# Vector-engine schedule for the first-layer GCN sums: count-unit widening interleaved with the early block ends

A Trainium2 kernel in raw Bass, reviewed for correctness before it was run.

## The reference

~~~python
import numpy as np
import jax
import jax.numpy as jnp
def _softmax(x, axis=-1):
    return jax.nn.softmax(x, axis=axis)
def _gelu(x):
    return jax.nn.gelu(x, approximate=True)
def _silu(x):
    return jax.nn.silu(x)
def _sigmoid(x):
    return jax.nn.sigmoid(x)
def _layernorm(x, axis=-1, eps=1e-05):
    m = jnp.mean(x, axis=axis, keepdims=True)
    v = jnp.var(x, axis=axis, keepdims=True)
    return (x - m) / jnp.sqrt(v + eps)
def _scatter_add(tgt, idx, src, axis=0):
    return tgt.at[idx].add(src)
def _segment_sum(src, seg, n):
    return jax.ops.segment_sum(src, seg, n)
kernel_name = 'mk_gnn_resnorm_d2_gnn_r32_d59480'
def setup_inputs(seed: int=0):
    np.random.seed(seed)
    _w = jnp.asarray
    def _rec_inputs():
        import jax
        import jax.numpy as jnp
        _gk = jax.random.key(seed)
        x = -0.000202 + 1 * jax.random.normal(jax.random.fold_in(_gk, 1), (3125, 128), jnp.float32)
        src = jax.random.randint(jax.random.fold_in(_gk, 2), (100000,), 0, 3125, jnp.int32)
        dst = jax.random.randint(jax.random.fold_in(_gk, 3), (100000,), 0, 3125, jnp.int32)
        _o = jnp.argsort(dst, stable=True)
        src = src[_o]
        dst = dst[_o]
        edge_type_8 = jax.random.randint(jax.random.fold_in(_gk, 12), (100000,), 0, 8, jnp.int32)
        return (x, src, dst, edge_type_8)
    x, src, dst, edge_type_8 = _rec_inputs()
    def _L0_gnn_setup():
        import jax, jax.numpy as jnp
        import numpy as np
        N = 50000
        E = 25000
        DIN, DH, DOUT, DCTX = (128, 128, 128, 64)
        def gcn_conv(x, src, dst, W, b):
            n = x.shape[0]
            h = x @ W
            loop = jnp.arange(n, dtype=src.dtype)
            s = jnp.concatenate([src, loop])
            d = jnp.concatenate([dst, loop])
            deg = jax.ops.segment_sum(jnp.ones(s.shape, h.dtype), d, num_segments=n)
            dinv = jax.lax.rsqrt(jnp.maximum(deg, 1.0))
            norm = dinv[s] * dinv[d]
            msgs = h[s] * norm[:, None]
            return jax.ops.segment_sum(msgs, d, num_segments=n) + b
        key = jax.random.key(seed)
        ks = jax.random.split(key, 8)
        x = jax.random.normal(ks[0], (N, DIN), jnp.float32)
        edge_index = jax.random.randint(ks[1], (2, E), 0, N, dtype=jnp.int64)
        ctx = jax.random.normal(ks[2], (1, DCTX), jnp.float32)
        init = lambda k, shp, fan: jax.random.normal(k, shp, jnp.float32) / np.sqrt(fan).astype(np.float32)
        W1 = init(ks[3], (DIN, DH), DIN)
        b1 = jnp.zeros((DH,), jnp.float32)
        W2 = init(ks[4], (DH, DOUT), DH)
        b2 = jnp.zeros((DOUT,), jnp.float32)
        Wg = init(ks[5], (DCTX, DOUT), DCTX)
        bg = jnp.zeros((DOUT,), jnp.float32)
        Wb = init(ks[6], (DCTX, DOUT), DCTX)
        return {'x': x, 'ctx': ctx, 'W1': W1, 'b1': b1, 'W2': W2, 'b2': b2, 'Wg': Wg, 'bg': bg, 'Wb': Wb, 'edge_index': edge_index}
    _L0_gnn_all = _L0_gnn_setup()
    _L0_gnn_in = {k: v for k, v in _L0_gnn_all.items() if k in ('ctx', 'W1', 'b1', 'W2', 'b2', 'Wg', 'bg', 'Wb')}
    del _L0_gnn_all
    def _L1_gnn_setup():
        import jax, jax.numpy as jnp
        import numpy as np
        N_ENT = 3125
        def _rgcn_layer(x, W, SW, b, src, dst, rel):
            xt = jnp.einsum('nd,rde->rne', x, W)
            msg = xt[rel, src]
            agg = jax.ops.segment_sum(msg, dst, num_segments=x.shape[0])
            return jax.nn.relu(agg + x @ SW + b)
        key = jax.random.key(seed)
        ks = jax.random.split(key, 8)
        d, R, E = (128, 8, 18750)
        scale = 1.0 / np.sqrt(d)
        return {'entity_emb': jax.random.normal(ks[0], (N_ENT, d), dtype=jnp.float32), 'w1': jax.random.normal(ks[1], (R, d, d), dtype=jnp.float32) * scale, 'sl1': jax.random.normal(ks[2], (d, d), dtype=jnp.float32) * scale, 'b1': jnp.zeros((d,), dtype=jnp.float32), 'w2': jax.random.normal(ks[3], (R, d, d), dtype=jnp.float32) * scale, 'sl2': jax.random.normal(ks[4], (d, d), dtype=jnp.float32) * scale, 'b2': jnp.zeros((d,), dtype=jnp.float32), 'edge_index': jax.random.randint(ks[5], (2, E), 0, N_ENT, dtype=jnp.int64), 'edge_type': jax.random.randint(ks[6], (E,), 0, R, dtype=jnp.int64)}
    _L1_gnn_all = _L1_gnn_setup()
    _L1_gnn_in = {k: v for k, v in _L1_gnn_all.items() if k in ('w1', 'sl1', 'b1', 'w2', 'sl2', 'b2')}
    del _L1_gnn_all
    return {'x': x, 'src': src, 'dst': dst, 'edge_type_8': edge_type_8, 'L0_gnn_ctx': _L0_gnn_in['ctx'], 'L0_gnn_W1': _L0_gnn_in['W1'], 'L0_gnn_b1': _L0_gnn_in['b1'], 'L0_gnn_W2': _L0_gnn_in['W2'], 'L0_gnn_b2': _L0_gnn_in['b2'], 'L0_gnn_Wg': _L0_gnn_in['Wg'], 'L0_gnn_bg': _L0_gnn_in['bg'], 'L0_gnn_Wb': _L0_gnn_in['Wb'], 'L1_gnn_w1': _L1_gnn_in['w1'], 'L1_gnn_sl1': _L1_gnn_in['sl1'], 'L1_gnn_b1': _L1_gnn_in['b1'], 'L1_gnn_w2': _L1_gnn_in['w2'], 'L1_gnn_sl2': _L1_gnn_in['sl2'], 'L1_gnn_b2': _L1_gnn_in['b2']}
def reference(x, src, dst, edge_type_8, L0_gnn_ctx, L0_gnn_W1, L0_gnn_b1, L0_gnn_W2, L0_gnn_b2, L0_gnn_Wg, L0_gnn_bg, L0_gnn_Wb, L1_gnn_w1, L1_gnn_sl1, L1_gnn_b1, L1_gnn_w2, L1_gnn_sl2, L1_gnn_b2):
    import jax
    import jax.numpy as jnp
    def _L0_gnn_ref(x, ctx, W1, b1, W2, b2, Wg, bg, Wb, edge_index):
        import jax, jax.numpy as jnp
        import numpy as np
        N = 50000
        E = 25000
        DIN, DH, DOUT, DCTX = (128, 128, 128, 64)
        def gcn_conv(x, src, dst, W, b):
            n = x.shape[0]
            h = x @ W
            loop = jnp.arange(n, dtype=src.dtype)
            s = jnp.concatenate([src, loop])
            d = jnp.concatenate([dst, loop])
            deg = jax.ops.segment_sum(jnp.ones(s.shape, h.dtype), d, num_segments=n)
            dinv = jax.lax.rsqrt(jnp.maximum(deg, 1.0))
            norm = dinv[s] * dinv[d]
            msgs = h[s] * norm[:, None]
            return jax.ops.segment_sum(msgs, d, num_segments=n) + b
        src, dst = (edge_index[0], edge_index[1])
        gate = jax.nn.sigmoid(ctx @ Wg + bg)
        bias = ctx @ Wb
        h = jax.nn.leaky_relu(gcn_conv(x, src, dst, W1, b1), negative_slope=0.2)
        out = gcn_conv(h, src, dst, W2, b2)
        return out * gate + bias
    def _L1_gnn_ref(entity_emb, w1, sl1, b1, w2, sl2, b2, edge_index, edge_type):
        import jax, jax.numpy as jnp
        import numpy as np
        N_ENT = 3125
        def _rgcn_layer(x, W, SW, b, src, dst, rel):
            xt = jnp.einsum('nd,rde->rne', x, W)
            msg = xt[rel, src]
            agg = jax.ops.segment_sum(msg, dst, num_segments=x.shape[0])
            return jax.nn.relu(agg + x @ SW + b)
        src, dst = (edge_index[0], edge_index[1])
        x = _rgcn_layer(entity_emb, w1, sl1, b1, src, dst, edge_type)
        x = _rgcn_layer(x, w2, sl2, b2, src, dst, edge_type)
        return x
    edge_index = jnp.stack([src, dst])
    x = _layernorm(x + _L0_gnn_ref(x, L0_gnn_ctx, L0_gnn_W1, L0_gnn_b1, L0_gnn_W2, L0_gnn_b2, L0_gnn_Wg, L0_gnn_bg, L0_gnn_Wb, edge_index), axis=-1)
    x = _layernorm(x + _L1_gnn_ref(x, L1_gnn_w1, L1_gnn_sl1, L1_gnn_b1, L1_gnn_w2, L1_gnn_sl2, L1_gnn_b2, edge_index, edge_type_8), axis=-1)
    return x
_drawn_inputs = setup_inputs
def setup_inputs(seed=0):
    import zlib
    import numpy as np
    out = dict(_drawn_inputs(seed))
    spreads = {'L0_gnn_b1': (0.0, 0.287),
     'L0_gnn_b2': (0.0, 0.1),
     'L0_gnn_bg': (0.0, 0.8),
     'L1_gnn_b1': (0.0, 0.708),
     'L1_gnn_b2': (0.0, 2.0)}
    factors = {'L0_gnn_W1': 8.0, 'L0_gnn_Wg': 3.507}
    for name, (base, spread) in spreads.items():
        noise = np.random.default_rng([zlib.crc32(name.encode()), seed]).standard_normal(out[name].shape)
        drawn = base * np.exp(spread * noise) if base else spread * noise
        out[name] = jnp.asarray(drawn.astype(out[name].dtype))
    for name, factor in factors.items():
        out[name] = (out[name] * factor).astype(out[name].dtype)
    return out
~~~

## The kernel before

This version passed the check below.

Parts that the change does not touch are left out, as marked.

~~~python
import concourse.bass as bass
from concourse import mybir
from contextlib import ExitStack
N_NODES, D, R, CTX = 3125, 128, 8, 64
E = 100000
P = 128
TILES = -(-N_NODES // P)
NP = TILES * P
LAST = N_NODES - (TILES - 1) * P
BATCH = 1024
CH = BATCH // P
NB = -(-E // BATCH)
TAIL = E - (NB - 1) * BATCH
FULL = 96
CHUNKS = -(-E // P)
W = 64
PASSES = NP // W
NO_NODE = 8191
LN_EPS = 1e-5
SLOPE = 0.2
BANK = 512
NBLK = -(-NP // BANK)
EARLY_SUMS = 4
BLOCK_ORDER = ((1, 2, 3, 4, NBLK - 1, NBLK - 2, 0), (0, NBLK - 2, *range(1, NBLK - 2), NBLK - 1))
BLOCK_BUFFER = ((1, 0, 1, 0, 0, 1, 0), (0, 1, 0, 1, 0, 1, 0))
FEATURES_AFTER = {4: (0, 1), 5: (2, 3, 4), 6: (5,)}
EDGES_AFTER = {4: (0, 1, 2), 5: (3, 4, 5), 6: (6, 7)}
PAIR = 2
GROUPS = -(-NP // (PAIR * P))
STRIPS = GROUPS * P
GKEYS = PAIR * TILES
CELLS = CH * GKEYS
UNITS = NP // (PAIR * CH)
UNIT_BLOCK = BANK // (PAIR * CH)
PAIRS = UNITS // 2
GROUP_PAIRS = P // (2 * CH)
HOT_RING = 2
PREP_SETS = ((0,), (1, 2), (3, 4, 5, 6), (7, 8, 9, 10, 11, 12))
FIRST_COLS = -(-CHUNKS // P)
EARLY = len(PREP_SETS[0]) * P
HALF = 32
HCOLS = HALF * R
RSTRIP = 2 * PAIR
HSTRIPS = HALF // RSTRIP
RKEYS = R * TILES
RCELLS = PAIR * RKEYS
USED, MADE = 44, 56
LAST_BLOCK = 256
RGROUPS = -(-MADE * HALF // (PAIR * P))
RSTRIPS = RGROUPS * P
REL_TURNS = [range(a, min(a + 4, RGROUPS)) for a in range(0, RGROUPS, 4)]
PER_CHUNK = 4
BACK, WIN = 32, 64
GATHERS, ONEHOTS, HOTS, RINGS = 6, 4, 4, 4
AHEAD = 2
QUAD = 4 * HALF
STAGES3 = 4
CONV = 12
AHEAD_CONV = CONV - 2
LANE = HCOLS // 2
ABOVE = 2.0 ** 8
BELOW = 2.0 ** -1
WIDE2, LEAD2 = 8, 2
WIDE1, LEAD1 = 10, 8
UNIT = PAIR * CH
EARLY_STRIPS, EARLY_FROM = 12, 3
STAGES = 8
TBANKS = 6
FAST_STAGES, FAST_BANKS = 6, 4
WIN_BANK = 6
DST, ROW, SRC, EDGE_ARRAYS = range(4)
EDGE_COLS = NB * CH
STAY = (MADE // 2 - 1, USED // 2 - 1)
PAIR_ORDER3 = [*STAY, *(w - 1 for w in STAY)]
PAIR_ORDER3 += [w for w in range(MADE // 2) if w not in PAIR_ORDER3]
QUAD_ORDER3 = list(dict.fromkeys(w // 2 for w in PAIR_ORDER3))
QUAD_END3 = [max(p for p, w in enumerate(PAIR_ORDER3) if w // 2 == i) for i in QUAD_ORDER3]
SUM_SLOTS3 = (2, 6, 0, 4)
assert NB * BATCH >= E and NB % 2 == 0 and NP % W == 0 and CELLS <= BANK and RCELLS <= BANK
assert NBLK % 2 == 1 and UNITS % 2 == 0
assert USED % 4 == 0 and MADE % 4 == 0 and E // N_NODES * PER_CHUNK == P
assert tuple(g for s in PREP_SETS for g in s) == tuple(range(GROUPS))
assert E % P and PER_CHUNK * (CHUNKS - 1) - BACK + WIN >= N_NODES
def block_width(b):
    return min(BANK, NP - b * BANK)
class Gathers:
    def __init__(self, first_node):
        self.first_node = first_node
        self.first = (first_node - BACK) // PER_CHUNK + 1
        self.slots = -(-(CHUNKS - self.first) // CH)
        whole = NP - LAST_BLOCK
        self.blocks = [(a, min(a + BANK, whole)) for a in range(first_node, whole, BANK)] + [(whole, NP)]
        self.in_slot = [[] for _ in range(self.slots)]
        self.end_slot = []
        self.batch_end = {}
        slot = 0
        for q, (a, b) in enumerate(self.blocks):
            for c in range(self.first, CHUNKS):
                base = PER_CHUNK * c - BACK
                if base + WIN > a and base < b:
                    batch = (c - self.first) // CH
                    slot = max(slot, batch)
                    self.batch_end[batch] = (slot, len(self.in_slot[slot]))
                    self.in_slot[slot].append((c, max(a, base), min(b, base + WIN), q))
            self.end_slot.append(slot)
            slot = min(slot + 1, self.slots - 1)
    def chunks(self, batch):
        first = self.first + CH * batch
        return first, min(CH, CHUNKS - first)
class Made:
    def __init__(self, slots):
        pairs, others = USED // 2, MADE - USED
        self.buffer, self.number, self.made, self.tenant, begin = [0, 1], [0, 1], [2], [None, None], []
        for w in range(pairs):
            begin.append(HSTRIPS * len(self.number))
            own, held = 2 * ((w + 1) % 2), w - 1 if w else None
            places = [own, own + 1]
            last = w + 1 == pairs
            for n in range(others - 2, others) if last else range((others - 2) * w // (pairs - 1), (others - 2) * (w + 1) // (pairs - 1)):
                self.buffer.append(own + n % 2 if last else own)
                self.number.append(USED + n)
                self.tenant.append(held)
                places = [own + 1, own]
            if w + 1 < pairs:
                for place in places:
                    self.tenant.append(held if place not in self.buffer[begin[w] // HSTRIPS:] else None)
                    self.buffer.append(place)
                    self.number.append(2 * (w + 1) + place % 2)
                self.made.append(len(self.number))
        assert len(self.number) == MADE and sorted(self.number) == list(range(MADE))
        n, gap = TILES, 2
        begin.append(max(HSTRIPS * MADE, begin[-1] + 2 * HSTRIPS))
        self.pieces = [[] for _ in range(begin[-1])]
        for w in range(pairs):
            own = begin[w + 1] - begin[w] - (gap if w + 1 == pairs else 0)
            for i in range(own):
                self.pieces[begin[w] + gap + i].append((w, n * i // own, n * (i + 1) // own))
        cost = [max(10, 4 + 5 * sum(b - a for _, a, b in p)) if k >= EARLY_STRIPS else 0 for k, p in enumerate(self.pieces)]
        until = [sum(cost[:k]) for k in range(len(cost) + 1)]
        steps, slots = len(self.pieces), slots - 1
        cuts = [0] + [next(k for k in range(steps + 1) if until[k] * slots >= until[steps] * min(s + 1, slots)) for s in range(1, slots + 1)]
        self.steps = [range(a, b) for a, b in zip(cuts, cuts[1:])] + [range(0)]
        self.quad_slot = [next(s for s, r in enumerate(self.steps) if min(begin[2 * i + 2] + gap, begin[-1]) - 1 in r) for i in range(USED // 4)]
    def stores(self, j):
        return self.buffer[:j].count(self.buffer[j])
def spread_sums(slots):
    n, pairs, sums = TILES, MADE // 2, []
    for s in range(slots):
        a, b = (n + n * (pairs - 1) * min(t, slots - 3) // (slots - 3) for t in (s, s + 1))
        sums.append([(j, max(a - j * n, 0), min(b - j * n, n)) for j in range(pairs) if a < (j + 1) * n and b > j * n])
    quads = [next(s for s, r in enumerate(sums) if (end, n) in [(j, k) for j, _, k in r]) + 1 for end in QUAD_END3]
    return sums, quads
def tile_order(gathers, quad_slots):
    ends = [(s + 1, t) for t, s in enumerate(quad_slots)]
    for (a, b), s in zip(gathers.blocks, gathers.end_slot):
        ends += [(s + 1, t) for t in range(a // P, b // P)]
    at, waiting = {}, sorted(ends)
    for s in range(gathers.slots):
        if waiting and waiting[0][0] <= s:
# ... lines 160 to 174 left out
def gnn_kernel(nc, x, src, dst, rel, ctx_in, W1, b1, W2, b2, Wg, bg, Wb, w1, sl1, rb1, w2, sl2, rb2, out):
    f32, i32, f16, bf16 = mybir.dt.float32, mybir.dt.int32, mybir.dt.float16, mybir.dt.bfloat16
    f32r, u16, u8 = mybir.dt.float32r, mybir.dt.uint16, mybir.dt.uint8
    ALU, ACT, AX = mybir.AluOpType, mybir.ActivationFunctionType, mybir.AxisListType
    table_gcn = nc.dram_tensor("table_gcn", (NP, D), f32).ap()
    tables_rel = [nc.dram_tensor(f"table_rel{n}", (NP * R, D), f32).ap() for n in range(2)]
    rcounts_dram = nc.dram_tensor("rcounts", (MADE, P, TILES * LANE), u16).ap()
    counts_dram = [nc.dram_tensor(f"counts{b}", (P, TILES, block_width(b) // 2), u16).ap() for b in range(NBLK)]
    with ExitStack() as stack:
        place = {}
        def sb(name, shape, dt=f32):
            place[name] = nc.sbuf_base
            return stack.enter_context(nc.sbuf_tensor(name, shape, dt))
        def sb_over(name, shape, dt, under, at=0):
            return nc.alloc_sbuf_tensor_at(name, shape, dt, offset=-(-place[under] // 32) * 32 + at)
        def sem(name):
            return stack.enter_context(nc.semaphore(name))
# ... lines 192 to 237 left out
        BLOCK_WORDS = TILES * BANK // 2
# ... lines 239 to 246 left out
        HALF_COLS = TILES * HCOLS
        hot_mem = sb("hot_mem", [P, HALF_COLS], f16)
        PAIR_COLS = 2 * CH * P
# ... lines 250 to 254 left out
        HALF_WORDS = TILES * LANE
# ... lines 256 to 265 left out
        LOW_TILES = (NP // 2 // D, BATCH // D)
# ... lines 267 to 294 left out
        ps = stack.enter_context(nc.psum_tensor("ps", [P, 8, BANK], f32))
# ... lines 296 to 346 left out
        XG = -(-TILES // 4)
        EDGE_LOADS, W_LOADS = 9, 14
        CTX_BANK, DEG_BANK, KEY_BANK, COUNT_BANK, FAULT_BANK = 4, 4, 6, 7, 5
        TURN_BANK, SPREAD_BANK, FEAT_BANK = 4, 5, 6
        SUM_BANK, QUAD_BANK, ROW_BANK, GATHER_BANK = 4, 5, 6, 7
# ... lines 352 to 369 left out
        RESIDENT = (*range(EARLY_SUMS + 2), NBLK, NBLK + 1)
        loads_until = [len([j for j in range(i + 1) if sum_buffer[j] == sum_buffer[i] and j not in RESIDENT]) for i in range(2 * NBLK)]
        assert all(sum_buffer[i] == sum_block[i] % 2 for i in range(EARLY_SUMS + 2)) and NBLK == 7
        normed_until, fast_rows = [], []
        for b in BLOCK_ORDER[1]:
# ... lines 375 to 379 left out
        def sum_units(i):
            if block_width(sum_block[i]) < BANK:
                return [list(node_tiles(b)) for b in BLOCK_ORDER[0]]
            return [[t] for t in (range(TILES) if i < EARLY_SUMS else tiles_in_order)]
        units1 = [(i, k, tiles) for i in range(2 * NBLK) for k, tiles in enumerate(sum_units(i))]
        units_until = [len([0 for j, _, _ in units1 if j < i]) for i in range(2 * NBLK + 1)]
        def by_dve1(c):
            return units1[c][0] >= EARLY_SUMS and c % 2 == 1
        dve_until = [len([0 for c in range(n) if by_dve1(c)]) for n in range(len(units1) + 1)]
        def widened1(c):
# ... lines 390 to 399 left out
        def wait_to_widen1(eng, c):
            i, k, _ = units1[c]
            if i < EARLY_SUMS:
                eng.wait_ge(units_copied, block_pairs(sum_block[i]))
            elif i not in RESIDENT:
# ... lines 405 to 437 left out
        LOOP_BATCHES = NB * PASSES
        WINDOWS = 4
# ... lines 440 to 446 left out
        TAIL_BANKS = (2, 3, ROW_BANK, 1)
# ... lines 448 to 469 left out
        STARTS_AT, KEYS_AT, RELS_AT, FAULTS_AT, FLAG_AT = {1: 0, 2: 2, 3: 8}, {1: 4, 2: 14, 3: 22}, 25, 23, 24
        KEYS_TURNED, RELS_TURNED = {1: 5, 2: 15, 3: 23}, 26
        GATE_AT, ROOTS_AT, TURN_AT = 20, 23, 27
        LOW_AT = TURN_AT + 7
        def early_products(h):
            n, both = TILES + 1, []
            for i in range(EARLY_SUMS):
                at, pairs = h - block_pairs(sum_block[i]) - 1, UNIT_BLOCK // 2
                if i == 0:
# ... lines 479 to 590 left out
        def _(sp):
# ... lines 592 to 669 left out
            def rest_of(slow):
                if not slow:
                    blocks_stored(sp)
                    for i in range(EARLY_SUMS + 2, NBLK):
                        load_block(i)
                    for s in range(XG + 3):
# ... lines 676 to 794 left out
        def _(act):
# ... lines 796 to 812 left out
            def evacuate_units(h):
                b, at = 2 * h // UNIT_BLOCK, 2 * h % UNIT_BLOCK * PAIR * CH
                if b >= 2 and at == 0:
                    act.wait_ge(counts_stored[b % 2], 16 * (b // 2))
                    if b - 2 in BLOCK_ORDER[0][:EARLY_SUMS]:
                        act.wait_ge(block_summed, BLOCK_ORDER[0].index(b - 2) + 1)
                act.wait_ge(unit_counted, h + 1)
# ... lines 820 to 839 left out
            act_units = [0]
            def widen1_until(end):
                for c in range(act_units[0], min(end, len(units1))):
                    if not by_dve1(c):
# ... lines 844 to 846 left out
            for h in range(PAIRS):
# ... lines 848 to 857 left out
                for g in range(XG):
# ... lines 859 to 861 left out
                    if h == TURN_AT + 4 + g:
                        high_part(g)
                for i in range(EARLY_SUMS):
                    if h == block_pairs(sum_block[i]) + 1 + UNIT_BLOCK // 2:
                        copy_early(i)
                if h:
                    evacuate_units(h - 1)
                early = [units_until[i] + k + 1 for i, k in early_products(h + 1) if k < TILES] if h + 1 < PAIRS else []
                if early:
                    widen1_until(early[-1])
            evacuate_units(PAIRS - 1)
            widen1_before = act_units[0]
            def rest_of(slow):
# ... lines 875 to 905 left out
                def gcn_layers():
                    act_units[0] = widen1_before
                    for i in range(EARLY_SUMS, NBLK):
                        widen1_until(units_until[i + 1] + LEAD1)
                        for n in FEATURES_AFTER[i]:
                            high_part(XG + n)
                    widen1_until(units_until[NBLK] + LEAD1 + 6)
                    high_part(2 * XG - 1)
                    for s in range(XG + 3):
                        if s < XG:
                            widen1_until(units_until[NBLK + s + 1] + LEAD1)
                        if s == XG:
                            deviation(s - 1)
# ... lines 919 to 1059 left out
        def _(pe):
# ... lines 1061 to 1132 left out
            def early_product(i, k):
# ... lines 1134 to 1142 left out
                if i == 0 and k % 4 == 0:
                    pe.wait_ge(low_ready, k // 4 + 1)
                add_unit(units_until[i] + k)
            def add_unit(c):
                i, k, tiles = units1[c]
# ... lines 1148 to 1184 left out
            def rest_of(slow):
# ... lines 1186 to 1215 left out
                def sum_counts(i):
                    if i < EARLY_SUMS + 2:
                        pe.wait_ge(early_copied, i - 1)
                    else:
                        pe.wait_ge(block_read, i - 1)
                    for c in range(units_until[i], units_until[i + 1]):
                        if i == NBLK:
                            t = units1[c][2][0]
# ... lines 1224 to 1268 left out
                def gcn_layers():
                    for i in range(EARLY_SUMS, NBLK):
                        sum_counts(i)
                        for s in FEATURES_AFTER[i]:
# ... lines 1273 to 1474 left out
        def _(dve):
# ... lines 1476 to 1602 left out
            def low_part_of(n):
                dve.wait_ge(high_ready, n + 1)
                nc.vector.tensor_tensor(split_low(n), split_features(n), split_high(n).bitcast(f32), ALU.subtract).then_inc(low_ready, 1)
            for h in range(PAIRS):
                for n in range(1, len(PREP_SETS)):
                    if h == STARTS_AT[n]:
                        find_starts(n)
                    if h == KEYS_AT[n]:
                        make_keys(n)
                if h == KEYS_AT[3] + 1:
                    dve.sem_inc(degrees_ready, 1)
                if h == RELS_AT:
                    make_rel_keys()
                if h == FAULTS_AT:
                    find_faults()
                if h == GATE_AT + 2:
                    dve.wait_ge(gate_ready, 1)
                    nc.vector.scalar_tensor_tensor(out=shift[:, :], in0=cols[:, 1:2], scalar=gate[:, 0:1], in1=ps[:, CTX_BANK, 1:2],
                                                   op0=ALU.mult, op1=ALU.add).then_inc(shift_ready, 1)
                if h == ROOTS_AT + 2:
                    dve.wait_ge(degrees_sqrt, 1)
                    nc.vector.reciprocal(dinv_col[:, :, :], dinv_col[:, :, :]).then_inc(roots_ready, 1)
                if h == FLAG_AT + 1:
                    find_flag()
                for g in range(XG):
                    if h == TURN_AT + 2 + g:
                        scale_x(g)
                    if h == TURN_AT + 5 + g:
                        low_part_of(g)
                pair_hots(h)
            dve.wait_ge(mode_ready, 1)
            steps_before = steps[0]
            def rest_of(slow):
                steps[0] = steps_before
                plan = products(slow)
                def copy_edges(c, bank):
                    dve.wait_ge(edges_turned, c + 1)
                    if slow:
                        nc.vector.tensor_copy(edges[:, :, :, c], ps[:, bank, 0:EDGE_ARRAYS * NB].rearrange("p (a b) -> p a b", a=EDGE_ARRAYS))\
                            .then_inc(edges_copied, 1)
                    else:
                        nc.vector.tensor_tensor(edges[:, DST, :, c], ps[:, bank, 0:NB],
                                                chunk_base.rearrange("p (b c) -> p b c", c=CH)[:, :, c], ALU.subtract)
                        nc.vector.tensor_copy(edges[:, ROW, :, c].bitcast(i32), ps[:, bank, NB:2 * NB]).then_inc(edges_copied, 1)
                def make_onehot(batch, u, base):
                    nc.vector.tensor_tensor(
                        onehot[:, u, :, :],
                        edges[:, DST, bass.ds(batch, 1), :].rearrange("p a c -> p (a c)").unsqueeze(2).to_broadcast([P, CH, W]),
                        node_id[:, bass.ds(base, W)].unsqueeze(1).to_broadcast([P, CH, W]),
                        ALU.is_equal).then_inc(onehot_ready, 1)
                def windows(loop, total):
                    def body(k, p):
                        base = p * W
                        for u in range(2):
                            make_onehot(2 * k + u, u, base)
                        for u in range(2):
                            n = p * NB + 2 * k + u + loop * LOOP_BATCHES
                            dve.wait_ge(window_ready, WINDOWS + n + 1)
                            dve.wait_ge(window_free, n + 2)
                            part = total[:, bass.ds(base, W)]
                            nc.vector.tensor_tensor(part, part, ps[:, WIN_BANK + u, 0:W], ALU.add).then_inc(window_free, 1)
                    for_batches(dve, body)
                    dve.wait_ge(window_free, (loop + 1) * LOOP_BATCHES + 2)
                def layer_norm(norm):
                    for t in range(TILES):
                        dve.wait_ge(y_turned, norm * XG + t // 4 + 1)
                        last = nc.vector.bn_stats(stats[:, t, :], ps[:, t // 4, (t % 4) * P:(t % 4 + 1) * P])
                    then(last)
                    for t in range(TILES):
                        last = nc.vector.bn_aggr(mv[:, t, :], stats[:, t, :])
                    last.then_inc(var_ready, 1)
                    dve.wait_ge(std_ready, norm + 1)
                    then(nc.vector.reciprocal(rstd[:, :], std[:, :]))
                    for t in range(TILES):
                        nc.vector.tensor_scalar(xn[:, t, :], ps[:, t // 4, (t % 4) * P:(t % 4 + 1) * P], mv[:, t, 0:1],
                                                rstd[:, t:t + 1], ALU.subtract, ALU.mult).then_inc(normed, 1)
                def copy_back(g, bank):
                    n = block_width(g)
                    dve.wait_ge(xn_turned, g + 1)
                    nc.vector.tensor_copy(xT[:, g * BANK:g * BANK + n], ps[:, bank, 0:n]).then_inc(xT_copied, 1)
                def norm_group(p):
                    own, bank = node_tiles(BLOCK_ORDER[1][p]), WIN_BANK + p % 2
                    tiles = slice(own[0], own[-1] + 1)
                    dve.wait_ge(y_turned, p + 1)
                    for t in own:
                        last = nc.vector.bn_stats(stats[:, t, :], ps[:, bank, (t % 4) * P:(t % 4 + 1) * P])
                    then(last)
                    for t in own:
                        last = nc.vector.bn_aggr(mv[:, t, :], stats[:, t, :])
                    last.then_inc(var_ready, 1)
                    dve.wait_ge(std_ready, p + 1)
                    then(nc.vector.reciprocal(rstd[:, tiles], std[:, tiles]))
                    for t in own:
                        nc.vector.tensor_scalar(xn[:, t, :], ps[:, bank, (t % 4) * P:(t % 4 + 1) * P], mv[:, t, 0:1],
                                                rstd[:, t:t + 1], ALU.subtract, ALU.mult).then_inc(normed, 1)
                def copy_group_back(p):
                    b = BLOCK_ORDER[1][p]
                    at = slice(b * BANK, b * BANK + block_width(b))
                    dve.wait_ge(xn_turned, p + 1)
                    nc.vector.tensor_copy(xT[:, at], ps[:, WIN_BANK + p % 2, 0:block_width(b)]).then_inc(xT_copied, 1)
                def strip_hots(k):
                    u, first = k % HOTS, strip_pair(k)
                    if k >= HOTS:
                        dve.wait_ge(rstrip_counted, k - HOTS + 1)
                    for hot, n, a in ((rlow_hot, P, 0), (rcell_hot, RCELLS, 1)):
                        last = nc.vector.tensor_tensor(hot[:, u, :, :], each_h[:, 0:n, :],
                                                       rel_cols[:, a, first:first + 2].unsqueeze(1).to_broadcast([P, n, 2]), ALU.is_equal)
                    last.then_inc(rhots_ready, 1)
                def copy_table(p):
                    for q in range(rows_before(p), rows_before(p + 1)):
                        if q % 2 == 0:
                            dve.wait_ge(product_done, q + 1)
                            if q >= FAST_STAGES:
                                dve.wait_ge(stored[q % FAST_STAGES], 16 * (q // FAST_STAGES))
                            nc.vector.tensor_copy(fast_stage[:, q % FAST_STAGES, :], ps[:, q % FAST_BANKS, :]).then_inc(dve_evac, 1)
                            if q >= first_early:
                                strip_hots(early_strip(q))
                def end_sum(i):
                    layer, n = i // NBLK, block_width(sum_block[i])
                    cut = slice(sum_block[i] * BANK, sum_block[i] * BANK + n)
                    dve.wait_ge(block_summed, i + 1)
                    (second_layer_end if layer else first_layer_end)(ps[:, DEG_BANK + i % 2, 0:n], cut).then_inc(block_read, 1)
                def end_early(i):
                    cut = slice(sum_block[i] * BANK, (sum_block[i] + 1) * BANK)
                    dve.wait_ge(early_copied, i + 1)
                    first_layer_end(acc[:, cut], cut).then_inc(block_read, 1)
                dve_units = [0]
                def widen1_until(end):
                    for c in range(dve_units[0], min(end, len(units1))):
                        if by_dve1(c):
                            wait_to_widen1(dve, c)
                            nc.vector.tensor_copy(in_units(wide_unit(c)), narrow_unit(c)).then_inc(dve_wide1, 1)
                    dve_units[0] = max(dve_units[0], end)
                def gcn_layers():
                    dve.wait_ge(base_ready, 1)
                    for i in range(EARLY_SUMS):
                        end_early(i)
                    for i in range(EARLY_SUMS, NBLK + 1):
                        if i < NBLK:
                            widen1_until(units_until[i + 1] + LEAD1)
                            end_sum(i)
                        features = FEATURES_AFTER[i] if i < NBLK else (XG - 1,)
                        if i in EDGES_AFTER:
                            for c in EDGES_AFTER[i]:
                                copy_edges(c, WIN_BANK + c % 2)
                        if i == NBLK:
                            widen1_until(units_until[NBLK] + LEAD1 + 6)
                        for s in features:
                            low_part_of(XG + s)
                    for s in range(XG + 3):
                        if s < XG:
                            widen1_until(units_until[NBLK + s + 1] + LEAD1)
                            end_sum(NBLK + s)
                        if s == XG:
                            norm_group(s - 1)
                        if s >= 3:
                            copy_table(s - 3)
                        if 1 <= s < XG:
                            norm_group(s - 1)
                        if 2 <= s <= XG + 1:
                            copy_group_back(s - 2)
                            low_part_of(2 * XG + s - 2)
                def scale_sums(sums_, cut):
                    if slow:
                        then(nc.vector.tensor_tensor(acc[:, cut], sums_, dinv[:, cut], ALU.mult))
                        return
                    to, own, by = in_units(acc[:, cut]), in_units(sums_), in_units(dinv[:, cut])
                    nc.vector.scalar_tensor_tensor(out=to[:, :, 0, :], in0=own[:, :, 0, :], scalar=BELOW, in1=by[:, :, 0, :],
                                                   op0=ALU.mult, op1=ALU.mult)
                    then(nc.vector.tensor_tensor(to[:, :, 1, :], own[:, :, 1, :], by[:, :, 1, :], ALU.mult))
                def first_layer_end(sums_, cut):
                    scale_sums(sums_, cut)
                    then(nc.vector.tensor_scalar(acc[:, cut], acc[:, cut], cols[:, 0:1], None, ALU.add))
                    then(nc.vector.scalar_tensor_tensor(out=acc[:, cut], in0=acc[:, cut], scalar=SLOPE, in1=acc[:, cut],
                                                        op0=ALU.mult, op1=ALU.max))
                    return nc.vector.tensor_tensor(tin[:, cut], acc[:, cut], dinv[:, cut], ALU.mult)
                def second_layer_end(sums_, cut):
                    scale_sums(sums_, cut)
                    then(nc.vector.tensor_scalar(acc[:, cut], acc[:, cut], gate[:, 0:1], shift[:, 0:1], ALU.mult, ALU.add))
                    return nc.vector.tensor_tensor(acc[:, cut], acc[:, cut], xT[:, cut], ALU.add)
                everything = slice(0, NP)
                if slow:
                    for c in range(CH):
                        copy_edges(c, c)
                    dve.wait_ge(edges_copied, CH)
                    dve.wait_ge(nodes_ready, 1)
                    blocks_stored(dve)
                    then(nc.vector.memset(dinv[:, :], 1.0))
                    windows(0, dinv)
                    then(nc.vector.tensor_scalar(dinv[:, :], dinv[:, :], 1.0, None, ALU.max))
                    nc.vector.reciprocal(dinv[:, :], dinv[:, :]).then_inc(deg_ready, 1)
                    dve.wait_ge(deg_sqrt, 1)
                    nc.vector.tensor_tensor(tin[:, :], xT[:, :], dinv[:, :], ALU.mult).then_inc(tin_ready, 1)
                def table_copies(layer):
                    for g, kind, k, q in plan[layer]:
                        if g % 2:
                            continue
                        dve.wait_ge(product_done, g + 1)
                        if kind == "table":
                            n = table_view(layer, k)[1]
                            if q >= STAGES:
                                dve.wait_ge(stored[q % STAGES], 16 * (q // STAGES))
                            nc.vector.tensor_copy(stage[:, q % STAGES, 0:n], ps[:, g % TBANKS, 0:n]).then_inc(dve_evac, 1)
                        else:
                            n = block_width(k)
                            own = acc[:, k * BANK:k * BANK + n]
                            if layer < 2:
                                nc.vector.tensor_copy(own, ps[:, g % TBANKS, 0:n]).then_inc(dve_evac, 1)
                            else:
                                nc.vector.tensor_scalar(own, ps[:, g % TBANKS, 0:n], cols[:, 1 + layer:2 + layer], None,
                                                        ALU.add).then_inc(dve_evac, 1)
                def copy_sums2(u):
                    dve.wait_ge(half_summed, TILES * (u + 1))
                    if u >= 2:
                        dve.wait_ge(quad_summed, (u - 2) // 2 + 1)
                    at = 2 * (u % 2)
                    for l in range(2):
                        own = slice(l * HALF // 2, (l + 1) * HALF // 2)
                        to = relsums[2][:, at:at + 2, :].rearrange("p h (r d) -> p h d r", r=R)[:, :, own, :]
                        sums_ = ps[:, sum_bank2(u), 0:2 * HCOLS].rearrange("p (h d r) -> p h d r", h=2, r=R)[:, :, own, :]
                        if l:
                            nc.vector.tensor_copy(to, sums_).then_inc(half_copied, 1)
                        else:
                            nc.vector.tensor_scalar(to, sums_, BELOW, None, ALU.mult)
                def node_onehots(layer, n):
                    m = first_batch[layer] + n
                    first, chunks = gathers[layer].chunks(n)
                    if m >= ONEHOTS:
                        dve.wait_ge(batch_done, m - ONEHOTS + 1)
                    nc.vector.tensor_tensor(nodehot[:, m % ONEHOTS, 0:chunks, :], cell_h[:, 0:WIN].unsqueeze(1).to_broadcast([P, chunks, WIN]),
                                            spread(chunk_of[DST][:, first:first + chunks], WIN), ALU.is_equal).then_inc(node_hots, 1)
                def first_rows(r, bank):
                    dve.wait_ge(row_product, 2 * r + 1)
                    if 2 * r >= STAGES3:
                        done, n = row_stored(r, 0)
                        dve.wait_ge(done, n)
                    nc.vector.tensor_copy(stage3[:, (2 * r) % STAGES3, :], ps[:, bank, :]).then_inc(row_first, 1)
                def low_tile(r, bank):
                    t = row_order[r]
                    dve.wait_ge(tile_high, r + 1)
                    nc.vector.tensor_tensor(low3(t), ps[:, bank, 0:P], high3(t).bitcast(f32), ALU.subtract).then_inc(tile_low, 1)
                def widen2(k):
                    for i in range(tiles_until(k - 1), tiles_until(k)):
                        if by_dve2(i):
                            wait_to_widen2(dve, i)
                            nc.vector.tensor_copy(in_lanes(wide_tile2(i)), narrow_tile2(i)).then_inc(dve_wide2, 1)
                widened = [0]
                def widen_until(end):
                    for i in range(widened[0], min(end, STEPS3)):
                        if i % 2:
                            wait_to_widen(dve, i, i == 1)
                            nc.vector.tensor_copy(in_lanes(wide_tile(i)), narrow_tile(i)).then_inc(dve_wide, 1)
                    widened[0] = max(widened[0], end)
                def add_input(f):
                    at = slice(finals[f][3][0] * P, (finals[f][3][-1] + 1) * P)
                    _, is_block, i, _ = finals[f]
                    if is_block:
                        dve.wait_ge(gather_out, first_block[3] + i + 1)
                    else:
                        dve.wait_ge(quad_out, first_quad[3] + i + 1)
                    nc.vector.tensor_tensor(tin[:, at], tin[:, at], xT[:, at], ALU.add).then_inc(sum_ready, 1)
                def norm_final(f):
                    tiles, bank = finals[f][3], 2 + f % 2
                    at = slice(tiles[0], tiles[-1] + 1)
                    dve.wait_ge(sum_turned, f + 1)
                    for n, t in enumerate(tiles):
                        last = nc.vector.bn_stats(stats[:, t, :], ps[:, bank, n * P:(n + 1) * P])
                    then(last)
                    for t in tiles:
                        last = nc.vector.bn_aggr(mv[:, t, :], stats[:, t, :])
                    last.then_inc(spread_ready, 1)
# ... lines 1874 to 1950 left out
_INS = ['x', 'src', 'dst', 'edge_type_8', 'L0_gnn_ctx', 'L0_gnn_W1', 'L0_gnn_b1', 'L0_gnn_W2', 'L0_gnn_b2', 'L0_gnn_Wg',
        'L0_gnn_bg', 'L0_gnn_Wb', 'L1_gnn_w1', 'L1_gnn_sl1', 'L1_gnn_b1', 'L1_gnn_w2', 'L1_gnn_sl2', 'L1_gnn_b2']
def kernel(**inputs):
# ... lines 1954 to 1959 left out
    for name in _INS:
        a = _np.ascontiguousarray(inputs[name])
        arrays[f"in_{name}"] = a
        args[name] = nc.dram_tensor(f"in_{name}", a.shape, _mybir.dt.from_np(a.dtype), kind="ExternalInput").ap()
    out = nc.dram_tensor("out_0", (N_NODES, D), _mybir.dt.float32, kind="ExternalOutput").ap()
# ... lines 1965 to 1968 left out
~~~

## The change

The four early block sums are finished on the vector engine by `end_early`, and in the old order all four ran before the vector engine widened any count unit of sums 4 and 5. The change spreads that widening between the four ends through `EARLY_ENDS = (8, 16, 25, 33)`. The tensor engine should then get its operands for sums 4 and 5 sooner instead of waiting behind elementwise work. The arithmetic, buffers and totals stay as they were; only the vector engine's instruction order moves.

~~~diff
--- before.py
+++ after.py
@@ -20,8 +20,9 @@
 SLOPE = 0.2
 BANK = 512
 NBLK = -(-NP // BANK)
 EARLY_SUMS = 4
+EARLY_ENDS = (8, 16, 25, 33)
 BLOCK_ORDER = ((1, 2, 3, 4, NBLK - 1, NBLK - 2, 0), (0, NBLK - 2, *range(1, NBLK - 2), NBLK - 1))
 BLOCK_BUFFER = ((1, 0, 1, 0, 0, 1, 0), (0, 1, 0, 1, 0, 1, 0))
 FEATURES_AFTER = {4: (0, 1), 5: (2, 3, 4), 6: (5,)}
 EDGES_AFTER = {4: (0, 1, 2), 5: (3, 4, 5), 6: (6, 7)}
@@ -1734,9 +1735,10 @@
                             nc.vector.tensor_copy(in_units(wide_unit(c)), narrow_unit(c)).then_inc(dve_wide1, 1)
                     dve_units[0] = max(dve_units[0], end)
                 def gcn_layers():
                     dve.wait_ge(base_ready, 1)
-                    for i in range(EARLY_SUMS):
+                    for i, widened_ in enumerate(EARLY_ENDS):
+                        widen1_until(units_until[EARLY_SUMS] + widened_)
                         end_early(i)
                     for i in range(EARLY_SUMS, NBLK + 1):
                         if i < NBLK:
                             widen1_until(units_until[i + 1] + LEAD1)
~~~

## The check

The check is the build for the chip, then a run in the instruction-level simulator with its race detector on. The run must end, and the outputs must be finite and agree with the reference within bounds. The ways it can end:

A. it passes
B. a data race: two accesses to the same memory (SBUF, PSUM or DRAM) that nothing orders, a PSUM bank conflict among them
C. a semaphore race: a wait that different increments can meet, or an increment or clear that is not ordered with a wait and can change what the wait sees
D. deadlock or hang: instructions wait on each other for ever, whether the build finds the cycle, the simulator stops, or the run times out
E. NaN or inf turns up in an output or on the way
F. wrong values: finite, but they differ from the reference by more than the check allows
G. a read of memory that was never written or still holds another tile's data, or an access out of bounds
H. the build refuses the kernel: no space, an operand or instruction that the hardware rules do not allow, or a check of the builder such as low-precision accumulation
I. the chip stops the program with an error

## The review, before the run

**Unit numbers.** `TILES` is 25 and `NBLK` is 7. Sums 0 to 3 have 25 units each, so `units_until[EARLY_SUMS]` is 100. Sum 4 is block 6 (128 wide) with 7 units, 100 to 106. Sum 5 is units 107 to 131, and sum 6 starts at 132. `by_dve1` gives the vector engine the odd units. The four new calls therefore widen up to 107, 115, 123 and 131.

**Safe: coverage.** `dve_units[0] = max(dve_units[0], end)` keeps each unit widened once. The later calls to 115 and 140 continue from 133, so `dve_wide1` still counts in ascending unit order.

**Safe: source data.** Sums 4 and 5 are in `RESIDENT`, so no block load is awaited. Unit 132, the first of block 0, is even and belongs to the scalar engine. The vector engine does not touch block 0 early.

**Safe: PSUM sum banks.** For sums 4 and 5 the tensor engine waits on `early_copied`, not `block_read`. Sum 6 still waits for `block_read` 5. The order of `block_read` increments is unchanged, and so are the numerics.

**Ring of wide units.** `WIDE1` is 10, so widening unit c must wait until unit c-10 has been multiplied. The tail of `wait_to_widen1` is not shown, but ten slots allow nothing else. The old order fits this: before `end_sum(4)` it stopped at `units_until[5] + LEAD1` = 115. Its last odd unit was 113, which needs only unit 103, inside sum 4.

- Before `end_early(0)`: unit 107 needs 97, which is done.
- Before `end_early(1)`: unit 115 needs 105, inside sum 4, which needs no `block_read`. Fine.
- Before `end_early(2)`: units 117 to 123 need 107 to 113, inside sum 5.
- Before `end_early(3)`: units 125 to 131 need 115 to 121, also inside sum 5.

So the tensor engine must now be well into sum 5 before the vector engine reaches `end_early(3)`, `end_sum(4)` and what follows.

**What the tensor engine does between sums 4 and 5.**
- `FEATURES_AFTER[4]` is blocks 1 and 2. If their gate is `block_read` 1 and 2, the first two early ends satisfy it.
- `EDGES_AFTER[4]` is `(0, 1, 2)`. The vector engine copies these with `copy_edges(c, WIN_BANK + c % 2)`, so edges 0 and 2 share bank 6 and the same columns. Turning edge 2 into that bank must wait for the copy of edge 0.

The copy of edge 0 comes after `end_sum(4)` in vector order, and so after all four new widening calls.

**Can the tensor engine turn edge 2 late enough to avoid this?** In the passing version the vector engine ran `copy_edges(2)` before it widened unit 115. Edge 2 must therefore be turned before unit 115 in the unchanged tensor program. The natural place is straight after sum 4, before unit 107. The Trainium skill's TensorE page says matmuls start and complete in program order, so unit 121 cannot overtake the turn.

The cycle:
1. The vector engine waits to widen unit 117, which needs unit 107 multiplied (at the latest unit 131, which needs 121).
2. The tensor engine stands before that unit at the turn of edge 2, waiting for edge 0 to leave bank 6.
3. Edge 0 is copied by the vector engine after `end_early(2)`, `end_early(3)` and `end_sum(4)`, all behind the blocked widening.

The scalar engine cannot break it. It widens even units and meets the same ring limit at about unit 118.

If the feature products also wait on `low_part_of(XG + s)` for a free bank, that closes a second cycle. The edge bank alone is enough.

**Least trusted place.** The third and fourth entries of `EARLY_ENDS`, 25 and 33, run more than `WIDE1` units past the end of sum 4 (7). The first two, 8 and 16, stay inside it. The remaining doubt is the hidden tensor-engine code, but the bank reuse and the old vector order pin it down.

A: 9%, B: 2%, C: 1%, D: 85%, E: 0.5%, F: 1%, G: 1%, H: 0.3%, I: 0.2%

Forecast: D

## The result

The version deadlocked.

~~~text
DeadlockException: Deadlock detected!
simulate(): machine quiescent with 11 timeline(s) still parked — deadlock:
  core 0 I-11777: parked on DeviceAcquire { device: Engine { engine: PE, component: WAIT_STAGE }, role: OTHER, parts: DeviceParts { mask: 65535, mode: 0 } }
  core 0 I-11777: parked on SemWait { wait: SyncWait { sync_type: semaphore, id: 132, ant_name: Some("edges_copied"), wait_mode: sem_ge_imm, wait_value: Some(1), wait_reg: None }, receive_overhead_ns: 29 }
  core 0 I-11778: parked on DeviceAcquire { device: Engine { engine: PE, component: WAIT_STAGE }, role: OTHER, parts: DeviceParts { mask: 65535, mode: 0 } }
  core 0 I-11780: parked on DeviceAcquire { device: Engine { engine: PE, component: WAIT_STAGE }, role: OTHER, parts: DeviceParts { mask: 65535, mode: 0 } }
  core 0 I-124: parked on SemWait { wait: SyncWait { sync_type: semaphore, id: 164, ant_name: Some("block_summed"), wait_mode: sem_ge_imm, wait_value: Some(8), wait_reg: None }, receive_overhead_ns: 0 }
  core 0 I-21255: parked on SemWait { wait: SyncWait { sync_type: semaphore, id: 163, ant_name: Some("unit_summed"), wait_mode: sem_ge_imm, wait_value: Some(108), wait_reg: None }, receive_overhead_ns: 7 }
  core 0 I-21257: parked on DeviceAcquire { device: Engine { engine: DVE, component: WAIT_STAGE }, role: OTHER, parts: DeviceParts { mask: 65535, mode: 0 } }
  core 0 I-5197: parked on SemWait { wait: SyncWait { sync_type: semaphore, id: 163, ant_name: Some("unit_summed"), wait_mode: sem_ge_imm, wait_value: Some(109), wait_reg: None }, receive_overhead_ns: 8 }
  core 0 I-5199: parked on DeviceAcquire { device: Engine { engine: Activation, component: WAIT_STAGE }, role: OTHER, parts: DeviceParts { mask: 65535, mode: 0 } }
  core 0 I-897: parked on SemWait { wait: SyncWait { sync_type: semaphore, id: 132, ant_name: Some("edges_copied"), wait_mode: sem_ge_imm, wait_value: Some(8), wait_reg: None }, receive_overhead_ns: 8 }
  Core 0: PE waits for DVE, DVE waits for PE.
  The program has branches, so an instruction said to be still to come may never run.
  Core 0: PE is stuck at I-11777 (Matmult, kernel.py:1191): edges_copied (Sem132) is 0 and must be >= 1. DVE I-21306 (TensorCopy, kernel.py:1647) would add 1, but comes 31 instructions after I-21255, where DVE is stuck; 15 more instructions would add to it.
  Core 0: DVE is stuck at I-21255 (TensorCopy, kernel.py:1735): unit_summed (Sem163) is 107 and must be >= 108. PE I-11782 (Matmult, kernel.py:1154) would add 1, but comes 4 instructions after I-11777, where PE is stuck; 206 more instructions would add to it.
[cut]
~~~

## The repair

A later version passed the same check. Against the failing version:

~~~diff
--- before.py
+++ after.py
@@ -15,19 +15,19 @@
 CHUNKS = -(-E // P)
 W = 64
 PASSES = NP // W
 NO_NODE = 8191
 LN_EPS = 1e-5
 SLOPE = 0.2
 BANK = 512
 NBLK = -(-NP // BANK)
 EARLY_SUMS = 4
-EARLY_ENDS = (8, 16, 25, 33)
+EARLY_ENDS = (8, 8, 10, 12)
 BLOCK_ORDER = ((1, 2, 3, 4, NBLK - 1, NBLK - 2, 0), (0, NBLK - 2, *range(1, NBLK - 2), NBLK - 1))
 BLOCK_BUFFER = ((1, 0, 1, 0, 0, 1, 0), (0, 1, 0, 1, 0, 1, 0))
 FEATURES_AFTER = {4: (0, 1), 5: (2, 3, 4), 6: (5,)}
 EDGES_AFTER = {4: (0, 1, 2), 5: (3, 4, 5), 6: (6, 7)}
 PAIR = 2
 GROUPS = -(-NP // (PAIR * P))
 STRIPS = GROUPS * P
 GKEYS = PAIR * TILES
 CELLS = CH * GKEYS
~~~

## Why

The fault is the added call `widen1_until(units_until[EARLY_SUMS] + widened_)`, run with the last two entries of `EARLY_ENDS = (8, 16, 25, 33)`. It makes the vector engine widen unit 117 and later units, whose ring places come free only as sum 5 is multiplied, before it copies any edge array. The tensor engine needs one of those copies before it can begin sum 5.

**The arithmetic.** Sums 0 to 3 have 25 units each, so `units_until[EARLY_SUMS]` is 100. Sum 4 is units 100 to 106 and sum 5 starts at 107. The wide ring has `WIDE1 = 10` places. Unit c therefore needs unit c-10 multiplied, which is `unit_summed` at c-9. The vector engine takes the odd units:
- The first call ends at 108. Its last unit is 107, which needs 98.
- The second call ends at 116. Its last unit is 115, which needs 106.
- The third call ends at 125. Its first odd unit is 117, which needs 108.

The tool reports DVE stuck at a `TensorCopy` on kernel.py:1735, the copy in `widen1_until`: "unit_summed (Sem163) is 107 and must be >= 108". That is unit 117, in the third trip of the `EARLY_ENDS` loop. The value 107 means that units 0 to 106, all of sums 0 to 4, were done.

**Code order.** On the vector engine the widening of unit 117 comes first. After it come `end_early(2)`, `end_early(3)`, `end_sum(4)` and then `copy_edges(c, WIN_BANK + c % 2)`, the only shown place that increments `edges_copied`. The tool puts the first such copy 31 instructions after the stuck one. On the tensor engine the stuck matmul I-11777 wants `edges_copied` at 1. It stands before I-11782, the matmul that would raise `unit_summed` to 108.

So DVE waits for a matmul behind PE's stuck point, and PE waits for a copy behind DVE's stuck point. The Activation wait for `unit_summed` at 109 fits unit 118 at the same ring limit, so that engine cannot break the cycle. The waits for `block_summed` at 8 and `edges_copied` at 8 are bystanders.

The version before was safe because its last widening before `copy_edges(0, ...)` ended at 115. Its last odd unit, 113, needs only 104.

**The repair.** `(8, 8, 10, 12)` puts the ends at 108, 108, 110 and 112. The last odd unit widened early is 111, which needs 102. No ring wait that the vector engine meets before the edge copies now asks for a unit past sum 4. This is a cure: the waits stay, and the order no longer closes a cycle.

- The third entry, 25 to 10, takes the wait that the tool names out of the third call.
- The fourth, 33 to 12, is needed as well. With 25 alone changed, unit 117 would be reached in the fourth call, still before the edge copies (not run).
- The second, 16 to 8, has nothing to do with this deadlock. The failing run got past unit 115 and stopped at 117.
- By this arithmetic any entries up to 17 avoid this cycle (not run).

**Not settled.** The tensor-engine line 1191 and the tail of `wait_to_widen1` are not printed. That I-11777 turns edge 2 into the bank of edge 0 is inferred from the value 1 and from `WIN_BANK + c % 2`. The c-9 rule is inferred from `WIDE1` and fits both reported waits. Whether the feature products would close a second cycle does not show.

## On a chip

It would hang on a chip too: both engines run their waits in order and neither semaphore can reach its value, so the run would end in a timeout. This rests on the code, on the tool's report, and on the Trainium skill's "Debugging Trainium Hangs", which lists an unsatisfiable set of semaphore waits as a cause of hangs; it was not run on a chip.

## The review in hindsight

The review named the fault and chose the right letter. The deciding step was to turn each entry of `EARLY_ENDS` into a unit number, subtract the ten ring places, and see that "units 117 to 123 need 107 to 113, inside sum 5". It then asked what stands between sums 4 and 5 on the tensor engine.

With that engine's code left out, it used the passing vector order instead: `copy_edges(2)` ran before unit 115 was widened, so edge 2 had to be turned before unit 115 was multiplied. The run bears out unit 117, the wait on the copy of edge 0, and the scalar engine held at unit 118. Its placing of the safe entries also holds, since the run passed unit 115. The second cycle, through the feature products, was offered only as a possibility, and the run does not show it.

## What to carry to other kernels

When work that fills a ring is moved earlier in one engine's order, take, for each piece moved, the last item it now reaches, subtract the ring depth, and find the item on the consuming engine that must be finished. Then list everything the consumer must pass before that item, and check that none of it waits, directly or through another engine, for an instruction the producer issues after that piece. Do this also at the borders between phases, where the consumer does other work under other semaphores: here the ring's limit crossed from sum 4 into sum 5, and the edge arrays lay between.
